# A change to a kernel

A Trainium2 kernel in raw Bass. Each change is traced through the code before it is run; then its result is given, and at the end why.

## The inputs

From the reference program:

~~~python
kernel_name = 'mk_decoder_postln_d1_seqx_r4_f5e23c'
~~~

The reference program's inputs, by name, type and shape:

~~~text
x: float32 [2, 1024, 256]
ctx_1024: float32 [2, 77, 256]
mask_Bx1xSxS2_fk0: float32 [2, 1, 1024, 77]
L0_attn_Wq: float32 [256, 256]
L0_attn_bq: float32 [256]
L0_attn_Wk: float32 [256, 256]
L0_attn_bk: float32 [256]
L0_attn_Wv: float32 [256, 256]
L0_attn_bv: float32 [256]
L0_attn_Wp: float32 [256, 256]
L0_attn_bp: float32 [256]
L0_xattn_Wq: float32 [256, 256]
L0_xattn_bq: float32 [256]
L0_xattn_Wk: float32 [256, 256]
L0_xattn_bk: float32 [256]
L0_xattn_Wv: float32 [256, 256]
L0_xattn_bv: float32 [256]
L0_xattn_Wo: float32 [256, 256]
L0_xattn_bo: float32 [256]
L0_ffn_Wg: float32 [256, 8]
L0_ffn_W1: float32 [8, 256, 512]
L0_ffn_b1: float32 [8, 512]
L0_ffn_W2: float32 [8, 512, 256]
L0_ffn_b2: float32 [8, 256]
~~~

## The kernel

This version passes the check below. Parts that the changes do not touch are left out, as marked.

~~~python
from contextlib import ExitStack
import concourse.bass as bass
from concourse import mybir
F32 = mybir.dt.float32
BF16 = mybir.dt.bfloat16
ALU = mybir.AluOpType
ACT = mybir.ActivationFunctionType
AX = mybir.AxisListType.X
P = 128
EPS = 1e-5
MASK_WEIGHT = 1000000.0
def decoder_layer(nc, x, ctx_in, mask, attn_w, attn_b, cross_w, cross_b, Wg, W1, b1, W2, b2, out):
    B, T, C = x.shape
    S2 = ctx_in.shape[1]
    H = 16
    DH = C // H
    CT = C // P
    NT = B * T // P
    TB = T // P
    E, _, HID = W1.shape
    HT = HID // P
    G = 4
    NG = H // G
    BLOCKS = B * NG
    HALF = 512
    UNITS = BLOCKS * (T // HALF)
    QT = HALF // P
    STACK = 6 * DH
    SCALE = float(DH) ** -0.5
    BLOCK_COLS = G * T
    with ExitStack() as scope:
        def sb(name, shape, dt=F32):
            return scope.enter_context(nc.sbuf_tensor(name, shape, dt))
        def sem(name):
            return scope.enter_context(nc.semaphore(name))
# ... lines 36 to 38 left out
        v_heads = dram("v_heads", (BLOCKS, T, G * 32), F32)
        shift_rows = dram("shift_rows", (2, 3 * G * QT, P), BF16)
        ROOM = B * T + P
        x_sorted = dram("x_sorted", (E * ROOM, C + 2), F32)
        y_token = dram("y_token", (2 * B * T + E * P, C), F32)
        big = sb("big", [P, 2 * BLOCKS * BLOCK_COLS], BF16)
        q_stack = big[:, 0:BLOCKS * BLOCK_COLS]
        k_stack = big[:, BLOCKS * BLOCK_COLS:]
        big_f = big[:].bitcast(F32)
        xt = sb("xt", [P, CT, B * T])
        probs = xt[:].rearrange("p a t -> p (a t)").rearrange("p (s q) -> p s q", q=HALF)
        v_ring = sb("v_ring", [P, 2, T // P, G * 32])
        number = sb("number", [P, NT], mybir.dt.int32)
        y = sb("y", [P, TB, BLOCKS, G * DH])
# ... lines 53 to 63 left out
        minus_one = sb("minus_one", [P, G * QT])
        mres = sb("mres", [P, 2, G * QT])
        m_rows = sb("m_rows", [P, 2, P], BF16)
        rsum = sb("rsum", [P, QT, G])
        head_mask = sb("head_mask", [P, P // DH])
        NS = 8
        bn = sb("bn", [P, NS, 6])
        mv = sb("mv", [P, NS, 2])
        std = sb("std", [P, NS])
        waited = sb("waited", [P, 2])
        shift = sb("shift", [P, NS])
# ... lines 75 to 81 stand in the diff
        psum = scope.enter_context(nc.psum_tensor("psum", [P, 8, 512], F32))
        pos = [0]
        def carve(n):
            pos[0] += n
            return big_f[:, pos[0] - n:pos[0]]
        w1_sb = carve(E * CT * HID).rearrange("p (e a h) -> p e a h", e=E, a=CT)
        q2t = carve(CT * B * T).rearrange("p (a t) -> p a t", a=CT)
        pt = carve(H * HALF).rearrange("p (h q) -> p h q", h=H)
        HB = P // DH
        k2bd = carve(B * CT * HB * S2).rearrange("p (b a k) -> p b a k", b=B, a=CT)
        v2 = carve(B * H * 32).rearrange("p (b h d) -> p b h d", b=B, h=H)
# ... lines 93 to 103 left out
        last_q, last_k = (BLOCKS - 1) * BLOCK_COLS // 2, (2 * BLOCKS - 1) * BLOCK_COLS // 2
# ... lines 105 to 111 left out
        wg_sb = carve(CT * E).rearrange("p (a e) -> p a e", a=CT)
        route = carve(8 * NT * E).rearrange("p (n t e) -> p n t e", n=8, t=NT)
        prob, others, first, second, chosen, before, weigh, logits = (route[:, i] for i in range(8))
# ... lines 115 to 119 left out
        earlier = carve(P)
        ones = carve(P)
# ... lines 122 to 135 left out
        xt_flat = xt[:].rearrange("p a t -> p (a t)")
# ... lines 137 to 149 left out
        s_ident, s_identb = sem("s_ident"), sem("s_identb")
        s_hm = sem("s_hm")
        ld_x, ld_w, ld_bias = sem("ld_x"), sem("ld_w"), sem("ld_bias")
        s_sign, s_bin = sem("s_sign"), sem("s_bin")
        s_ones = sem("s_ones")
        t_ready, t_evac = sem("t_ready"), sem("t_evac")
        qk_ready, hi_done, r_done, mid_done, lo_done = (sem(n) for n in ("qk_ready", "hi_done", "r_done", "mid_done", "lo_done"))
        part_stored = [sem(f"part_stored{i}") for i in range(4)]
        vp_ready, v_evac = sem("vp_ready"), sem("v_evac")
        v_stored = [sem(f"v_stored{i}") for i in range(2)]
        stack_loaded = sem("stack_loaded")
        v_loaded = [sem(f"v_loaded{i}") for i in range(2)]
        st_ready, exp_done, pv_done, o_copied = sem("st_ready"), sem("exp_done"), sem("pv_done"), sem("o_copied")
        sm_ready, sm_free, dve_own = sem("sm_ready"), sem("sm_free"), sem("dve_own")
        pool_own, parts_done = sem("pool_own"), sem("parts_done")
        rows_stored = sem("rows_stored")
        rows_loaded = [sem(f"rows_loaded{i}") for i in range(2)]
        x_biased = sem("x_biased")
        yt_ready, yt_evac, pj_ready, added, ln_done, xt_ready, xt_evac = (
            sem(n) for n in ("yt_ready", "yt_evac", "pj_ready", "added", "ln_done", "xt_ready", "xt_evac"))
        ld_ctx, c_ready, c_evac, kv_done = sem("ld_ctx"), sem("c_ready"), sem("c_evac"), sem("kv_done")
        q2_ready, q2_evac = sem("q2_ready"), sem("q2_evac")
        s2_ready, sc_done, mx_done, sub_done, exp2_done, ptr_ready, ptr_evac = (
            sem(n) for n in ("s2_ready", "sc_done", "mx_done", "sub_done", "exp2_done", "ptr_ready", "ptr_evac"))
        pv2_ready, o2_copied, ot_ready, y2_done = (sem(n) for n in ("pv2_ready", "o2_copied", "ot_ready", "y2_done"))
        mask_scaled, v2_ones = sem("mask_scaled"), sem("v2_ones")
        ld_w1, ld_w2, ld_wg = sem("ld_w1"), sem("ld_w2"), sem("ld_wg")
        s_upto, s_tri, s_fill, fill_known, fill_stored, tiles_known = (
            sem(n) for n in ("s_upto", "s_tri", "s_fill", "fill_known", "fill_stored", "tiles_known"))
        lg_ready, lg_sub, lg_exp, mask_ready, ranks_ready, placed, scattered = (
            sem(n) for n in ("lg_ready", "lg_sub", "lg_exp", "mask_ready", "ranks_ready", "placed", "scattered"))
        xs_loaded = [sem(f"xs_loaded{i}") for i in range(2)]
        xs_t, xst_evac, up_ready, hid_done, relu_done, down_ready, y_biased = (
            sem(n) for n in ("xs_t", "xst_evac", "up_ready", "hid_done", "relu_done", "down_ready", "y_biased"))
        ys_stored = [sem(f"ys_stored{i}") for i in range(2)]
        got = [sem(f"got{i}") for i in range(4)]
# ... lines 186 to 191 stand in the diff
        dest_done, bn_done, recip_done = sem("dest_done"), sem("bn_done"), sem("recip_done")
        out_stored, stats_done, sqrt_done = sem("out_stored"), sem("stats_done"), sem("sqrt_done")
        x_tok = x.rearrange("b (t p) c -> p (b t) c", p=P)
        out_tok = out.rearrange("b (t p) c -> p (b t) c", p=P)
        SM_UNIT = G * QT + 1
        SM_FIRST = 2 * G * QT + 1
        FIRST_MT = G * QT + 3
        MT_POS = 4
        def max_pos(i):
            return i if i < MT_POS else i + 1
        def sm_index(u, pos_):
            return u * SM_UNIT + (SM_FIRST + pos_)
        def sm_slot(q, pos_):
            return (SM_FIRST + q * SM_UNIT + pos_) % 2
        OT_ENTRY = 8
        def st_bank(i):
            return ST_BANK + (i if i < OT_ENTRY else i + 1) % 3
        ST_BANK, O_BANK = 4, 7
        def sm_tile(slot):
            return psum[:, 2 * slot:2 * slot + 2, :].rearrange("p a q -> p (a q)")
        def stack_ap(stack, n, rows, h, start, size):
            return stack[rows, bass.ds(n * BLOCK_COLS + (h * T + start), size)]
# ... lines 214 to 219 stand in the diff
        def _(sp):
            for g in range(4):
                sp.dma_start(x_sb[:, 4 * g:4 * g + 4, :], x_tok[:, 4 * g:4 * g + 4, :]).then_inc(ld_x, 16)
            for m, w in enumerate(attn_w + cross_w):
                sp.dma_start(w_raw[:, m], w.rearrange("(a p) c -> p a c", p=P)).then_inc(ld_w, 16)
            for i, b in enumerate((attn_b[0], attn_b[1], cross_b[0], cross_b[1])):
                sp.dma_start(bias_col[:, i, :], b.rearrange("(a p) -> p a", p=P),
                             allow_slow_non_contiguous=True).then_inc(ld_bias, 16)
            for i, b in enumerate((attn_b[2], attn_b[3])):
                sp.dma_start(bias_row[:, i, :], b.rearrange("(o c) -> o c", o=1).broadcast_to([P, C])).then_inc(ld_bias, 16)
            def store_parts(j):
# ... lines 231 to 237 stand in the diff
                sp.wait_ge(v_evac, j + 1)
                b, t0 = j // 4, j % 4 * 2 * P
                for k in range(2):
                    sp.dma_start(
                        v_heads[b * NG:(b + 1) * NG, t0 + k * P:t0 + (k + 1) * P, :].rearrange("g p c -> p g c"),
                        v_stage[:, j, k].rearrange("p (g h) d -> p g (h d)", g=NG)).then_inc(v_stored[j % 2], 16)
            by_block = qk_parts.rearrange("m j b (g h d) t -> m j (b g) d h t", g=NG, d=DH)
            def load_stacks(n):
                for m, stack, parts in ((0, q_stack, (0, 0, 0, 1, 1, 2)), (1, k_stack, (0, 1, 2, 0, 1, 0))):
                    for j, part in enumerate(parts):
                        sp.dma_start(stack_block(stack[DH * j:DH * (j + 1)], n).rearrange("d (h t) -> d h t", h=G),
# ... lines 249 to 251 left out
            for s in range(4):
                sp.wait_ge(part_stored[s], 32)
# ... lines 254 to 258 left out
            for s in range(4):
                sp.wait_ge(part_stored[s], 64)
# ... lines 261 to 265 left out
            def move_rows(n, q, u, pos_=MT_POS):
# ... lines 267 to 269 left out
                dst = q_stack[STACK:STACK + 3, bass.ds(n * BLOCK_COLS, BLOCK_COLS)].rearrange("p (h t) -> p h t", h=G)
# ... lines 271 to 278 left out
            sp.dma_start(q_stack[STACK:STACK + 3, 0:BLOCK_COLS].rearrange("p (h t) -> p h t", h=G)[:, :, 0:HALF],
# ... lines 280 to 293 left out
            with sp.Fori(1, BLOCKS - 2) as n:
                units(n)
            units(BLOCKS - 2, stacks=False)
            units(BLOCKS - 1, last=True, stacks=False)
# ... lines 298 to 301 left out
            for i, b in enumerate((cross_b[2], cross_b[3])):
                sp.dma_start(bias2_row[:, i, :], b.rearrange("(o c) -> o c", o=1).broadcast_to([P, C])).then_inc(ld_ctx, 16)
# ... lines 304 to 307 left out
            sp.dma_start(wg_sb, Wg.rearrange("(a p) e -> p a e", p=P)).then_inc(ld_wg, 16)
# ... lines 309 to 311 left out
            sp.dma_start(b2_rows, b2.rearrange("(o e) c -> o (e c)", o=1).broadcast_to([P, E * C])).then_inc(ld_w2, 16)
# ... lines 313 to 320 left out
            def load_tile(i, s):
                place = sp.value_load(tile_place[0:1, bass.ds(i, 1)], min_val=0, max_val=E * ROOM // P - 1)
                sp.dma_start(xs_in[:, s], x_sorted.rearrange("(n p) c -> n p c", p=P)[bass.ds(place, 1)].rearrange("o p c -> p (o c)")
# ... lines 324 to 345 left out
        def _(pool):
            own = [0]
            def link(ins):
                own[0] += 1
                ins.then_inc(pool_own, 1)
                pool.wait_ge(pool_own, own[0])
            link(nc.gpsimd.memset(ident[:], 0.0))
            nc.gpsimd.affine_select(out=ident[:], in_=ident[:], compare_op=ALU.not_equal, fill=1.0, base=0,
                                    pattern=[[-1, P]], channel_multiplier=1).then_inc(s_ident, 1)
            pool.wait_ge(s_ident, 1)
            nc.gpsimd.tensor_copy(ident_b[:], ident[:]).then_inc(s_identb, 1)
            nc.gpsimd.memset(v_stage[:, :, :, :, DH:32], 1.0).then_inc(v_ones, 1)
            link(nc.gpsimd.memset(head_mask[:], SCALE))
            link(nc.gpsimd.affine_select(out=head_mask[:], in_=head_mask[:], compare_op=ALU.is_ge, fill=0.0, base=0,
                                         pattern=[[-DH, P // DH]], channel_multiplier=1))
            nc.gpsimd.affine_select(out=head_mask[:], in_=head_mask[:], compare_op=ALU.is_ge, fill=0.0, base=DH - 1,
                                    pattern=[[DH, P // DH]], channel_multiplier=-1).then_inc(s_hm, 1)
            link(nc.gpsimd.memset(minus_one[:], -1.0))
# ... lines 364 to 370 stand in the diff
            for t in range(NT):
                nc.gpsimd.tensor_tensor(x_sb[:, t, :], x_sb[:, t, :], bias_row[:, 1, :], ALU.add).then_inc(x_biased, 1)
            def shifts(q, u, rounds, mt_done=None):
                pool.wait_ge(sm_free, mt_done)
                base = own[0]
                m, a, r = stat[:, q], mparts[:, q], mres[:, q]
                nc.gpsimd.tensor_tensor(a[:, 0], m, minus_one[:], ALU.mult).then_inc(pool_own, 1)
                pool.wait_ge(pool_own, rounds + 1)
                nc.gpsimd.tensor_tensor(r, m, a[:, 0], ALU.add).then_inc(pool_own, 1)
                pool.wait_ge(pool_own, rounds + 2)
                nc.gpsimd.tensor_tensor(a[:, 1], r, minus_one[:], ALU.mult).then_inc(pool_own, 1)
                pool.wait_ge(pool_own, rounds + 3)
                nc.gpsimd.tensor_tensor(r, r, a[:, 1], ALU.add).then_inc(pool_own, 1)
                pool.wait_ge(pool_own, rounds + 4)
                nc.gpsimd.tensor_tensor(a[:, 2], r, minus_one[:], ALU.mult).then_inc(parts_done, 1)
# ... lines 386 to 394 left out
            with pool.Fori(1, BLOCKS - 1) as n:
                block_shifts(n)
            own[0] = start + 8 + 8 * (BLOCKS - 1)
            pool.wait_ge(ld_ctx, 16 * (B + 3))
            pool.wait_ge(pv_done, 8 * (UNITS - 2))
            nc.gpsimd.tensor_scalar(mask_sb[:, :, :], mask_sb[:, :, :], -MASK_WEIGHT, None, ALU.mult).then_inc(mask_scaled, 1)
            nc.gpsimd.memset(v2[:, :, :, DH:32], 1.0).then_inc(v2_ones, 1)
            for t in range(NT):
                pool.wait_ge(xt_ready, t + 1)
                nc.gpsimd.tensor_tensor(x_sb[:, t, :], x_sb[:, t, :], bias2_row[:, 1, :], ALU.add).then_inc(x_biased, 1)
            for j in range(2 * NT):
                pool.wait_ge(mx_done, j + 1)
                nc.gpsimd.tensor_tensor(sc[:, j % 4], sc[:, j % 4],
                                        mx2[:, j % 4, :].unsqueeze(2).broadcast_to([P, HB, S2]), ALU.subtract).then_inc(sub_done, 1)
            pool.wait_ge(y2_done, 4 * NG)
            link(nc.gpsimd.iota(upto_i, [[1, 48]], base=0, channel_multiplier=0))
            nc.gpsimd.tensor_copy(upto, upto_i).then_inc(s_upto, 1)
            link(nc.gpsimd.memset(ones, 1.0))
            nc.gpsimd.affine_select(out=earlier, in_=ones, compare_op=ALU.is_ge, fill=0.0, base=-1,
                                    pattern=[[1, P]], channel_multiplier=-1).then_inc(s_tri, 1)
            link(nc.gpsimd.memset(fill, 0.0))
# ... lines 416 to 424 stand in the diff
                                                in_=x_ext[:, t, :], in_offset=None).then_inc(scattered, 16)
            def store_results(i, s):
                pool.wait_ge(y_biased, i + 1)
                if not (isinstance(i, int) and i == 0):
                    pool.wait_ge(ys_stored[1 - s], (i + s) * 8)
                if not (isinstance(i, int) and i == 0):
                    pool.wait_ge(store_turn, i)
                nc.gpsimd.tensor_tensor(waited[:, s:s + 1], minus_one[:, 0:1], minus_one[:, 0:1], ALU.add).then_inc(store_turn, 1)
                pool.indirect_dma_start(out=y_token[:, :], out_offset=bass.IndirectOffsetOnAxis(ap=dest[:, s:s + 1], axis=0),
                                        in_=y_out[:, s], in_offset=None).then_inc(ys_stored[s], 16)
            store_results(0, 0)
# ... lines 436 to 438 left out
            for t in range(NT):
                pool.wait_ge(scaled, t + 1)
                nc.gpsimd.tensor_tensor(x_sb[:, t, :], x_sb[:, t, :], gathered[:, t, 0], ALU.add).then_inc(first_added, 1)
        @block.scalar
        def _(act):
            act.wait_ge(ld_w, 16 * 8)
            nc.scalar.activation(w_bin[:, :, :, :], w_raw[:, 0:4], ACT.Sign).then_inc(s_sign, 1)
            act.wait_ge(ld_bias, 6 * 16)
            for k in range(16):
                act.wait_ge(t_ready, k + 1)
                if k < 8:
                    a, g = k // 4, k % 4
                    dst = xt[:, a, 512 * g:512 * (g + 1)]
                    src = psum[:, k % 4, :]
                else:
                    m = (k - 8 + 4) % 8
                    dst = wt[:, m]
                    src = psum[:, k % 4, :].rearrange("p (a o) -> p a o", a=CT)
# ... lines 457 to 473 stand in the diff
            def exps(n, q, first=False):
                u = n * 2 + q
                for kt in range(TB):
                    for h in range(G):
                        i = kt * G + h
                        act.wait_ge(st_ready, u * 32 + (i + 1))
                        if h == 0 and not (first and kt < 2):
                            act.wait_ge(pv_done, u * 8 + (kt - 1))
                        nc.scalar.activation(probs[:, kt % 2 * G + h, :], psum[:, st_bank(i), :], ACT.Exp,
                                             scale=SCALE).then_inc(exp_done, 1)
                    if kt == 0 and not first:
# ... lines 485 to 489 left out
            with act.Fori(1, BLOCKS - 1) as n:
                exps(n, 0)
                exps(n, 1)
            exps(BLOCKS - 1, 0)
            exps(BLOCKS - 1, 1)
# ... lines 495 to 500 left out
            def norm_apply(t, k):
                act.wait_ge(rstd_ready, k + 1)
                s = k % NS
                nc.scalar.activation(x_sb[:, t, :], x_sb[:, t, :], ACT.Identity, bias=shift[:, s:s + 1],
                                     scale=std[:, s:s + 1]).then_inc(ln_done, 1)
            def query_copy(j):
                ch, a = j // 2, j % 2
                act.wait_ge(q2_ready, j + 1)
                nc.scalar.activation(q2t[:, a, 512 * ch:512 * (ch + 1)], psum[:, 6 + a, :], ACT.Identity,
                                     bias=bias_col[:, 2, a:a + 1]).then_inc(q2_evac, 1)
            def proj_copies(stage):
                base = stage * NT
                for t in range(NT + (7 if stage else 11)):
                    if t < NT:
# ... lines 515 to 517 left out
                        nc.scalar.copy(yt[:, t % 2], psum[:, t % 2, 0:C].rearrange("p (a q) -> p a q", a=CT)).then_inc(yt_evac, 1)
                    if stage == 0 and t >= 12 and t % 2 == 0:
                        query_copy((t - 12) // 2)
                    if 7 <= t < NT + 7:
                        act.wait_ge(xt_ready, base + t - 6)
                        nc.scalar.copy(xt[:, :, (t - 7) * P:(t - 6) * P],
# ... lines 524 to 532 left out
            def pt_copies(j):
                c, tq, a = j // 8, j % 8 // 2, j % 2
                for s in range(2):
# ... lines 536 to 538 left out
                    nc.scalar.copy(pt[0:S2, a * HB + 4 * s:a * HB + 4 * s + 4, tq * P:(tq + 1) * P],
                                   psum[0:S2, 4 + s, :].rearrange("k (h q) -> k h q", h=4)).then_inc(ptr_evac, 1)
            def cross_out(c):
                for g in range(NG):
# ... lines 543 to 546 left out
                    nc.scalar.copy(o2_sb[:, g % 2], psum[:, 6 + g % 2, :]).then_inc(o2_copied, 1)
# ... lines 548 to 557 left out
            def xst_copy(i, s):
# ... lines 559 to 561 left out
                nc.scalar.copy(xst[:, s], psum[:, 6 + s, 0:C].rearrange("p (a q) -> p a q", a=CT)).then_inc(xst_evac, 1)
# ... lines 563 to 582 left out
            for t in range(NT + 4):
                if t < NT:
                    act.wait_ge(got[t // 4], 32)
                    nc.scalar.activation(gathered[:, t, 0], gathered[:, t, 0], ACT.Identity, scale=share1[:, t:t + 1]).then_inc(scaled, 1)
# ... lines 587 to 591 left out
        def _(dve):
            own = [0]
            def link(ins):
                own[0] += 1
                ins.then_inc(dve_own, 1)
                dve.wait_ge(dve_own, own[0])
            dve.wait_ge(ld_w, 16 * 8)
            link(nc.vector.tensor_reduce(alpha[:], w_raw[:, 0:4].rearrange("p m a c -> p (m a) c"), AX, ALU.add,
                                         apply_absolute_value=True))
            link(nc.vector.tensor_scalar(alpha[:], alpha[:], 1.0 / C, None, ALU.mult))
            dve.wait_ge(s_sign, 1)
            link(nc.vector.tensor_tensor(w_bin[:, :, :, :], w_bin[:, :, :, :], w_raw[:, 0:4], ALU.subtract))
            link(nc.vector.tensor_tensor(w_bin[:, :, :, :], w_bin[:, :, :, :], w_raw[:, 0:4], ALU.add))
            nc.vector.tensor_tensor(v_flat.rearrange("p (m c) -> p m c", c=C), v_flat.rearrange("p (m c) -> p m c", c=C),
                                    alpha[:].unsqueeze(2).broadcast_to([P, 8, C]), ALU.mult).then_inc(s_bin, 1)
# ... lines 607 to 613 stand in the diff
                    v_stage[:, j, :, :, 0:DH], psum[:, j % 4, :].rearrange("p (k h d) -> p k h d", k=2, h=H),
                    bias_row[:, 0, :].rearrange("p (h d) -> p h d", h=H).unsqueeze(1).broadcast_to([P, 2, H, DH]),
                    ALU.add).then_inc(v_evac, 1)
            for b in range(B):
                for j in range(8 * b, 8 * b + 8):
                    m, a = j // 4 % 2, j // 2 % 2
                    dve.wait_ge(hi_done, j + 1)
# ... lines 621 to 627 stand in the diff
                for j in range(4 * b, 4 * b + 4):
                    v_out(j)
            def row_max(q, i, k, slot, parts, last=None):
                dve.wait_ge(sm_ready, k + 1)
                if parts is not None:
                    dve.wait_ge(parts_done, parts)
                nc.vector.reduce_max(stat[:, q, i:i + 1], sm_tile(slot), AX).then_inc(sm_free, 1)
            def shift_row(q, k, slot):
                dve.wait_ge(sm_ready, k + 1)
                rows = psum[0:3 * G * QT, 2 * slot, :].bitcast(BF16)[:, 0:P]
                nc.vector.tensor_copy(m_rows[0:3 * G * QT, q], rows).then_inc(sm_free, 1)
            def normalise(n, q, u, bank, own_value):
# ... lines 640 to 644 left out
                nc.vector.tensor_tensor(dst.rearrange("p t n (h d) -> p t (n h) d", h=G), o[:, :, :, 0:DH],
                                        rsum[:].unsqueeze(3).broadcast_to([P, QT, G, DH]), ALU.mult).then_inc(normed, 1)
# ... lines 647 to 668 left out
            with dve.Fori(1, BLOCKS - 1) as n:
# ... lines 670 to 672 left out
            normalise(BLOCKS - 2, 1, UNITS - 3, OT_BANK, start + UNITS - 3)
# ... lines 674 to 676 left out
            normalise(BLOCKS - 1, 0, UNITS - 2, OT_BANK, start + UNITS - 2)
# ... lines 678 to 680 left out
            for a in range(CT):
                dve.wait_ge(c_ready, 2 + a)
                nc.vector.tensor_scalar(k2t[:, a], psum[:, 1 + a, 0:B * S2].rearrange("p (b k) -> p b k", b=B),
                                        bias_col[:, 3, a:a + 1], None, ALU.add).then_inc(c_evac, 1)
            dve.wait_ge(c_evac, 1 + CT)
            dve.wait_ge(s_hm, 1)
            for b in range(B):
                for a in range(CT):
                    nc.vector.tensor_tensor(k2bd[:, b, a].rearrange("p (h k) -> p h k", h=HB),
                                            k2t[:, a, b].unsqueeze(1).broadcast_to([P, HB, S2]),
                                            head_mask[:].unsqueeze(2).broadcast_to([P, HB, S2]), ALU.mult).then_inc(kv_done, 1)
            for b in range(B):
                dve.wait_ge(c_ready, 2 + CT + b)
                nc.vector.tensor_tensor(v2[0:S2, b, :, 0:DH], psum[0:S2, (3, 0)[b], 0:C].rearrange("p (h d) -> p h d", h=H),
                                        bias2_row[0:S2, 0, :].rearrange("p (h d) -> p h d", h=H), ALU.add).then_inc(kv_done, 1)
            dve.wait_ge(normed, UNITS - 1)
            normalise(BLOCKS - 1, 1, UNITS - 1, ST_BANK, start + UNITS - 1)
            own[0] = start + UNITS
            def norms(stage, last_step, add, also=None):
                base = stage * NT
                for t in range(last_step + 1):
# ... lines 702 to 712 left out
                    if t < NT:
                        add(t, base + t)
# ... lines 715 to 718 left out
                    if 3 <= t < NT + 3:
# ... lines 720 to 722 left out
                        nc.vector.scalar_tensor_tensor(out=shift[:, s:s + 1], in0=mv[:, s, 0:1], scalar=-1.0,
                                                       in1=std[:, s:s + 1], op0=ALU.mult, op1=ALU.mult).then_inc(rstd_ready, 1)
                    if also is not None:
                        also(t)
            def add_projected(t, k):
                dve.wait_ge(pj_ready, k + 1)
                dve.wait_ge(x_biased, k + 1)
                nc.vector.tensor_tensor(x_sb[:, t, :], x_sb[:, t, :], psum[:, 2 + t % 2, 0:C], ALU.add).then_inc(added, 1)
            norms(0, NT + 2, add_projected)
            dve.wait_ge(mask_scaled, 1)
            def cross_scores(j):
# ... lines 734 to 737 left out
                nc.vector.tensor_tensor(
                    out=sc[:, j % 4].rearrange("p (b h) k -> p b h k", b=2),
                    in0=psum[:, 2 * (j % 2):2 * (j % 2) + 2, 0:HB // 2 * S2].rearrange("p b (h k) -> p b h k", k=S2),
                    in1=mask_sb[:, t, :].unsqueeze(1).unsqueeze(1).broadcast_to([P, 2, HB // 2, S2]),
                    op=ALU.add).then_inc(sc_done, 1)
                dve.wait_ge(sc_done, j + 1)
                nc.vector.reduce_max(mx2[:, j % 4, :], sc[:, j % 4], AX).then_inc(mx_done, 1)
            def cross_norm(c):
                for g in range(NG):
# ... lines 747 to 750 left out
                    o = psum[:, 4 + g % 2, :].rearrange("p (t h d) -> p t h d", t=QT, h=G)
                    link(nc.vector.reciprocal(rsum[:], o[:, :, :, DH]))
                    b, half = c // 2, c % 2
                    nc.vector.tensor_tensor(y[:, half * QT:(half + 1) * QT, b * NG + g, :].rearrange("p t (h d) -> p t h d", h=G),
                                            o[:, :, :, 0:DH], rsum[:].unsqueeze(3).broadcast_to([P, QT, G, DH]), ALU.mult).then_inc(y2_done, 1)
            for j in range(2 * NT + LAG):
                if j < 2 * NT:
                    cross_scores(j)
                if j >= LAG and (j - LAG) % 8 == 7:
                    cross_norm((j - LAG) // 8)
            number_of = e_rows[:, 0].unsqueeze(1)
# ... lines 762 to 778 stand in the diff
                        link(nc.vector.tensor_scalar(x_ext[:, ts, C + 1], row_a[:, ts], -1.0, float(E), ALU.mult, ALU.add))
                        link(nc.vector.scalar_tensor_tensor(out=others[:, ts], in0=one[:, ts], scalar=-3e38, in1=values_[:, ts],
# ... lines 781 to 802 stand in the diff
            total, tiles, ends, other = (e_rows[:, i] for i in range(4))
            link(nc.vector.tensor_tensor(total, upto_row[:, NT], upto_row[:, 0], ALU.subtract))
            link(nc.vector.tensor_scalar(total, total, 1.0 / P, None, ALU.mult))
            begun = many[:, :, 0:NT]
            link(nc.vector.tensor_tensor(begun, bc(total, NT), upto[:, 0:NT].unsqueeze(1).broadcast_to([P, E, NT]), ALU.is_gt))
            link(nc.vector.reduce_sum(tiles, begun, AX))
            a, z = tiles, ends
            step = 1
            while step < E:
                link(nc.vector.tensor_copy(z[:, 0:step], a[:, 0:step]))
                link(nc.vector.tensor_tensor(z[:, step:], a[:, step:], a[:, 0:E - step], ALU.add))
                a, z = z, (other if z is ends else ends)
                step *= 2
            link(nc.vector.tensor_scalar(row_c[:, 0:1], a[:, E - 1:E], -1.0, None, ALU.add))
            tile_no = real[:, 0:SLOT_TILES]
            link(nc.vector.tensor_tensor(tile_no, upto[:, 0:SLOT_TILES], row_c[:, 0:1].broadcast_to([P, SLOT_TILES]), ALU.min))
            of_tile = many.rearrange("p a b -> p (a b)")[:, 0:SLOT_TILES * (E - 1)].rearrange("p (i e) -> p i e", e=E - 1)
            link(nc.vector.tensor_tensor(of_tile, a[:, 0:E - 1].unsqueeze(1).broadcast_to([P, SLOT_TILES, E - 1]),
# ... lines 821 to 823 left out
            link(nc.vector.tensor_scalar(starts, tiles, -1.0, float(ROOM // P), ALU.mult, ALU.add))
            link(nc.vector.tensor_tensor(of_tile, of_tile, starts[:, 0:E - 1].unsqueeze(1).broadcast_to([P, SLOT_TILES, E - 1]), ALU.mult))
            link(nc.vector.reduce_sum(tile_row[:, 0:SLOT_TILES], of_tile, AX))
            link(nc.vector.tensor_tensor(tile_row[:, 0:SLOT_TILES], tile_row[:, 0:SLOT_TILES], tile_no, ALU.add))
# ... lines 828 to 832 left out
            link(nc.vector.tensor_tensor(prob, prob, bc(row_a), ALU.mult))
            for one, top in ((first, top1), (second, top2)):
                link(nc.vector.tensor_tensor(weigh, one, prob, ALU.mult))
                link(nc.vector.reduce_sum(top, weigh, AX))
            link(nc.vector.tensor_tensor(row_a, top1, top2, ALU.add))
            link(nc.vector.reciprocal(row_a, row_a))
            link(nc.vector.tensor_tensor(share1, top1, row_a, ALU.mult))
            link(nc.vector.tensor_tensor(share2, top2, row_a, ALU.mult))
            def up_bias(i, s):
# ... lines 842 to 845 left out
                nc.vector.tensor_tensor(hid[:, s], psum[:, s, :].rearrange("p (a q) -> p a q", a=HT),
                                        b1_col[:, bass.ds(e, 1), :].rearrange("p o a -> p (o a)").unsqueeze(2).broadcast_to([P, HT, P]),
                                        ALU.add).then_inc(hid_done, 1)
# ... lines 849 to 853 left out
            def note(i, s):
# ... lines 855 to 859 left out
                nc.vector.scalar_tensor_tensor(out=noted[:, s:s + 1], in0=of_two[:, s:s + 1], scalar=-float(B * T),
                                               in1=xs_in[:, s, C:C + 1], op0=ALU.mult, op1=ALU.add).then_inc(dest_noted, 1)
            def down_bias(i, s):
# ... lines 863 to 868 left out
                nc.vector.tensor_tensor(y_out[:, s], psum[:, 4 + s, 0:C], b2_rows[:, bass.ds(e * C, C)], ALU.add).then_inc(y_biased, 1)
# ... lines 870 to 898 left out
            def add_second(t, k):
                dve.wait_ge(first_added, t + 1)
                nc.vector.scalar_tensor_tensor(out=x_sb[:, t, :], in0=gathered[:, t, 1], scalar=share2[:, t:t + 1],
                                               in1=x_sb[:, t, :], op0=ALU.mult, op1=ALU.add).then_inc(added, 1)
            norms(2, NT + 2, add_second)
        @block.tensor
        def _(pe):
# ... lines 906 to 927 left out
            for b in range(B):
                for j in range(8 * b, 8 * b + 8):
                    m, o, ch = j // 4 % 2, j // 2 % 2, j % 2
                    if j >= 4:
                        pe.wait_ge(r_done, j - 3)
                    t0 = b * T + ch * HALF
                    for a in range(CT):
                        mm = pe.matmul(psum[:, 4 + j % 4, :], wt[:, m, a, o * P:(o + 1) * P], xt[:, a, t0:t0 + HALF],
                                       start=(a == 0), stop=(a == CT - 1))
                    mm.then_inc(qk_ready, 1)
                for j in range(4 * b, 4 * b + 4):
                    if j >= 4:
                        pe.wait_ge(v_evac, j - 3)
                    for k in range(2):
                        t0 = (2 * j + k) * P
                        for a in range(CT):
                            mm = pe.matmul(psum[:, j % 4, k * C:(k + 1) * C], xt[:, a, t0:t0 + P], wt[:, 2, a, :],
                                           start=(a == 0), stop=(a == CT - 1))
                    mm.then_inc(vp_ready, 1)
            def max_tile(n, i, k, slot, free):
# ... lines 948 to 951 left out
                for c in range(T // 512):
                    mm = pe.matmul(psum[:, 2 * slot + c, :], stack_ap(q_stack, n, slice(0, STACK), h, q * HALF + t * P, P),
                                   stack_ap(k_stack, n, slice(0, STACK), h, c * 512, 512), start=True, stop=True)
# ... lines 955 to 967 left out
            def scores(n, q, kt, first, heads):
# ... lines 969 to 971 left out
                for h in heads:
# ... lines 973 to 978 left out
                        pe.wait_ge(exp_done, u * 32 + (back + 1))
                    pe.matmul(psum[:, st_bank(i), :], stack_ap(k_stack, n, slice(0, STACK + 3), h, kt * P, P),
                              stack_ap(q_stack, n, slice(0, STACK + 3), h, q * HALF, HALF), start=True, stop=True).then_inc(st_ready, 1)
            def values(n, q, kt, first):
                u = n * 2 + q
                pe.wait_ge(exp_done, u * 32 + (4 * kt + 4))
                if kt == 0:
                    pe.wait_ge(v_loaded[q], n * 16 + 16)
                    if not first:
                        pe.wait_ge(o_copied, u)
                for h in range(G):
# ... lines 990 to 999 stand in the diff
                    if u == 1 and i == 3:
                        shift_tile(0, FIRST_MT, FIRST_MT % 2, 1)
                    k = u * G * QT + i + (1 if u == 1 and i >= 3 else 0)
                    max_tile(0, i, k, k % 2, k - 1 if k >= 2 else None)
            def context(step):
                if step == 0:
                    pe.wait_ge(sm_free, sm_index(UNITS - 2, 0) + 1)
                    pe.wait_ge(ld_ctx, 16 * (B + 3))
                    for a in range(CT):
                        for b in range(B):
                            mm = pe.transpose(psum[:, 0, (a * B + b) * S2:(a * B + b + 1) * S2], ctx_sb[0:S2, b, a * P:(a + 1) * P],
                                              ident[0:S2, 0:S2])
                elif step <= CT:
                    o = step - 1
# ... lines 1014 to 1017 left out
                else:
                    b = step - 1 - CT
# ... lines 1020 to 1022 left out
            def unit_pe(n, q, first=False, maxima=True, rows=True, with_context=False):
# ... lines 1024 to 1031 left out
                for kt in range(TB):
                    if kt == 2 and rows:
                        pos_ = MT_POS if maxima else 0
                        shift_tile(1 - q, sm_index(u, pos_), sm_slot(q, pos_), u + 2)
                    if with_context and 2 <= kt < 3 + CT + B:
                        context(kt - 2)
                    maxima_of(2 * kt)
                    scores(n, q, kt, first, (0, 1))
                    maxima_of(2 * kt + 1)
                    scores(n, q, kt, first, (2, 3))
                    if kt == 1 and not first:
                        out_tile(u - 1, ST_BANK + OT_ENTRY % 3, u * 32 + (OT_ENTRY - 2))
                    if kt >= 1:
# ... lines 1045 to 1050 stand in the diff
                unit_pe(n, 0)
                unit_pe(n, 1)
            unit_pe(BLOCKS - 1, 0, maxima=False)
            unit_pe(BLOCKS - 1, 1, maxima=False, rows=False, with_context=True)
            values(BLOCKS - 1, 1, TB - 1, False)
            out_tile(UNITS - 1, ST_BANK, 32 * UNITS - 2)
            def project(stage):
                base, m = stage * NT, 3 + 4 * stage
                if stage == 0:
                    pe.wait_ge(sm_free, sm_index(UNITS - 2, 0) + 1)
                    pe.wait_ge(normed, UNITS)
# ... lines 1062 to 1094 left out
            def queries(j):
                ch, o = j // 2, j % 2
                pe.wait_ge(xt_evac, 4 * ch + 4)
                if j >= 2:
                    pe.wait_ge(q2_evac, j - 1)
                for a in range(CT):
                    mm = pe.matmul(psum[:, 6 + o, :], wt[:, 4, a, o * P:(o + 1) * P], xt[:, a, 512 * ch:512 * (ch + 1)],
                                   start=(a == 0), stop=(a == CT - 1))
                mm.then_inc(q2_ready, 1)
            def router(step):
                if 8 <= step < NT + 8:
                    t = step - 8
# ... lines 1107 to 1125 stand in the diff
            pe.wait_ge(v2_ones, 1)
            def cross_s(j):
                t, a = j // 2, j % 2
                if j >= 2:
                    pe.wait_ge(sc_done, j - 1)
                n_ = HB // 2 * S2
                for s in range(2):
                    mm = pe.matmul(psum[:, 2 * (j % 2) + s, 0:n_], q2t[:, a, t * P:(t + 1) * P],
                                   k2bd[:, t // TB, a, s * n_:(s + 1) * n_], start=True, stop=True)
                mm.then_inc(s2_ready, 1)
            def cross_t(j):
# ... lines 1137 to 1231 left out
def kernel(**inputs):
# ... lines 1233 to 1241 left out
    def group(prefix, names):
        return [a[f"L0_{prefix}_{n}"] for n in names]
# ... lines 1244 to 1249 left out
~~~

## The check

Each version is built for the chip and then run in the instruction-level simulator with its race detector on. The run must end, and the outputs must be finite and agree with the reference within bounds. A version can fail by a data race, a semaphore race, a deadlock, NaN or inf, wrong values, a read of memory that it has not written, or a refusal by the build. The simulator fills memory that was never written with NaN and refuses most reads of bytes that still belong to an earlier tile.

## Change 1, to the kernel above

~~~diff
--- before.py
+++ after.py
@@ -75,7 +75,10 @@
         y_flat = y[:].rearrange("p t n c -> p (t n c)")
         w_raw = y_flat.rearrange("p (m a c) -> p m a c", m=8, a=CT)
         resid = y_flat[:, 0:1024].rearrange("p (s q) -> p s q", s=2)
-        split = y_flat[:, 1024:4096].bitcast(BF16).rearrange("p (s j q) -> p s j q", s=4, j=3)
+        split_y = y_flat[:, 1024:4096].bitcast(BF16).rearrange("p (s j q) -> p s j q", s=4, j=3)
+        split_k = k_stack[:, BLOCKS // 2 * BLOCK_COLS:][:, 0:10 * 3 * 512].rearrange("p (s j q) -> p s j q", s=10, j=3)
+        def split(j):
+            return split_y[:, j % 14] if j % 14 < 4 else split_k[:, j - 4]
         v_flat = v_ring[:].rearrange("p s k c -> p (s k c)")
         w_bin = v_flat.rearrange("p (m a c) -> p m a c", m=4, a=CT)
         v_stage = q_stack[:, BLOCKS // 2 * BLOCK_COLS:].bitcast(F32).rearrange("p (s k h d) -> p s k h d", s=NT // 2, k=2, h=H)
@@ -186,6 +189,7 @@
         b1_turned, b1_there, w1_taken = sem("b1_turned"), sem("b1_there"), sem("w1_taken")
         turned, normed = sem("turned"), sem("normed")
         v_ones = sem("v_ones")
+        more_ones = sem("more_ones")
         store_turn = sem("store_turn")
         scaled, first_added, rstd_ready, dest_noted, compared = (
             sem(n) for n in ("scaled", "first_added", "rstd_ready", "dest_noted", "compared"))
@@ -214,6 +218,9 @@
         def stack_block(rows, n):
             return rows[:, bass.ds(n * BLOCK_COLS, BLOCK_COLS)]
         LAG = 3
+        GROUPS = [(0, 2), (2, 4)] + [(t, t + 4) for t in range(4, NT, 4)]
+        def rank_step(g):
+            return GROUPS[g][1] + (8 if g < 2 else 9)
         STACK_LOADS = 2 * 6 * 16
         block = scope.enter_context(nc.Block())
         @block.sync
@@ -231,7 +238,7 @@
                 b, m, a, ch = j // 8, j // 4 % 2, j // 2 % 2, j % 2
                 sp.wait_ge(lo_done, j + 1)
                 sp.dma_start(qk_parts[m, :, b, a * P:(a + 1) * P, ch * HALF:(ch + 1) * HALF].rearrange("j o t -> o j t"),
-                             split[:, j % 4]).then_inc(part_stored[j % 4], 16)
+                             split(j)).then_inc(part_stored[j % 4], 16)
             def store_v(j):
                 if j == 0:
                     sp.wait_ge(v_ones, 1)
@@ -364,7 +371,7 @@
             link(nc.gpsimd.memset(mparts[:], 0.0))
             link(nc.gpsimd.iota(number[:], [[P, NT]], base=B * T, channel_multiplier=1))
             link(nc.gpsimd.tensor_copy(x_ext[:, :, C], number[:]))
-            nc.gpsimd.memset(k_stack[STACK:STACK + 3, :], 1.0).then_inc(s_ones, 1)
+            nc.gpsimd.memset(k_stack[STACK:STACK + 3, 0:BLOCKS // 2 * BLOCK_COLS], 1.0).then_inc(s_ones, 1)
             pool.wait_ge(s_ones, 1)
             pool.wait_ge(t_ready, 8)
             pool.wait_ge(ld_bias, 6 * 16)
@@ -416,9 +423,9 @@
             link(nc.gpsimd.iota(fill_id, [[P, E]], base=2 * B * T, channel_multiplier=1))
             link(nc.gpsimd.tensor_copy(fill[:, :, C], fill_id))
             nc.gpsimd.memset(fill[:, :, C + 1], -1.0).then_inc(s_fill, 1)
-            for g in range(NT // 4):
+            for g, (t0, t1) in enumerate(GROUPS):
                 pool.wait_ge(placed, g + 1)
-                for t in range(4 * g, 4 * g + 4):
+                for t in range(t0, t1):
                     for k in range(2):
                         pool.indirect_dma_start(out=x_sorted[:, :],
                                                 out_offset=bass.IndirectOffsetOnAxis(ap=places[:, k, t:t + 1], axis=0),
@@ -457,17 +464,22 @@
                 nc.scalar.copy(dst, src).then_inc(t_evac, 1)
             def mid(j):
                 act.wait_ge(r_done, j + 1)
-                nc.scalar.copy(split[:, j % 4, 1], resid[:, j % 2]).then_inc(mid_done, 1)
+                nc.scalar.copy(split(j)[:, 1], resid[:, j % 2]).then_inc(mid_done, 1)
             for j in range(16):
                 m, a = j // 4 % 2, j // 2 % 2
                 act.wait_ge(qk_ready, j + 1)
-                if j >= 4:
-                    act.wait_ge(part_stored[j % 4], 16 * (j // 4))
-                nc.scalar.activation(split[:, j % 4, 0], psum[:, 4 + j % 4, :], ACT.Identity,
+                if j >= 14:
+                    act.wait_ge(part_stored[(j - 14) % 4], 16)
+                nc.scalar.activation(split(j)[:, 0], psum[:, 4 + j % 4, :], ACT.Identity,
                                      bias=bias_col[:, m, a:a + 1]).then_inc(hi_done, 1)
                 if j >= 1:
                     mid(j - 1)
             mid(15)
+            for s in range(4):
+                act.wait_ge(part_stored[s], 64)
+            act.wait_ge(s_ones, 1)
+            rest = slice(BLOCKS // 2 * BLOCK_COLS, BLOCKS * BLOCK_COLS)
+            nc.scalar.copy(k_stack[STACK:STACK + 3, rest], k_stack[STACK:STACK + 3, 0:BLOCKS // 2 * BLOCK_COLS]).then_inc(more_ones, 1)
             def copy_o(u):
                 act.wait_ge(pv_done, u * 8 + 8)
                 nc.scalar.copy(o_sb[:], psum[:, O_BANK, :]).then_inc(o_copied, 1)
@@ -607,7 +619,7 @@
             dve.wait_ge(ld_bias, 6 * 16)
             def lo(j):
                 dve.wait_ge(mid_done, j + 1)
-                nc.vector.tensor_tensor(split[:, j % 4, 2], resid[:, j % 2], split[:, j % 4, 1], ALU.subtract).then_inc(lo_done, 1)
+                nc.vector.tensor_tensor(split(j)[:, 2], resid[:, j % 2], split(j)[:, 1], ALU.subtract).then_inc(lo_done, 1)
             def v_out(j):
                 dve.wait_ge(vp_ready, j + 1)
                 nc.vector.tensor_tensor(
@@ -621,7 +633,7 @@
                     if j >= 2:
                         dve.wait_ge(lo_done, j - 1)
                     nc.vector.scalar_tensor_tensor(out=resid[:, j % 2], in0=psum[:, 4 + j % 4, :], scalar=bias_col[:, m, a:a + 1],
-                                                   in1=split[:, j % 4, 0], op0=ALU.add, op1=ALU.subtract).then_inc(r_done, 1)
+                                                   in1=split(j)[:, 0], op0=ALU.add, op1=ALU.subtract).then_inc(r_done, 1)
                     if j >= 8 * b + 1:
                         lo(j - 1)
                 lo(8 * b + 7)
@@ -762,17 +774,18 @@
             def bc(v, n=E):
                 return v.unsqueeze(2).broadcast_to([P, v.shape[1], n])
             def choose(g):
-                ts = slice(4 * g, 4 * g + 4)
+                t0, t1 = GROUPS[g]
+                ts, n = slice(t0, t1), t1 - t0
                 if g == 0:
                     dve.wait_ge(s_upto, 1)
                     link(nc.vector.tensor_scalar(e_rows[:, 0], upto[:, 0:E], -1.0, float(E), ALU.mult, ALU.add))
                     link(nc.vector.tensor_scalar(upto_row[:, 0], upto[:, 0:E], float(ROOM), None, ALU.mult))
-                dve.wait_ge(lg_ready, 4 * g + 4)
-                link(nc.vector.tensor_copy(logits[:, ts], psum[:, 6 + g % 2, 0:4 * E].rearrange("p (t e) -> p t e", e=E)))
+                dve.wait_ge(lg_ready, t1)
+                link(nc.vector.tensor_copy(logits[:, ts], psum[:, 6 + g % 2, 0:n * E].rearrange("p (t e) -> p t e", e=E)))
                 for values_, one, top in ((logits, first, best), (others, second, row_b)):
                     link(nc.vector.reduce_max(top[:, ts], values_[:, ts], AX))
                     link(nc.vector.tensor_tensor(one[:, ts], values_[:, ts], bc(top[:, ts]), ALU.is_equal))
-                    link(nc.vector.tensor_tensor(one[:, ts], one[:, ts], number_of.broadcast_to([P, 4, E]), ALU.mult))
+                    link(nc.vector.tensor_tensor(one[:, ts], one[:, ts], number_of.broadcast_to([P, n, E]), ALU.mult))
                     link(nc.vector.reduce_max(row_a[:, ts], one[:, ts], AX))
                     link(nc.vector.tensor_tensor(one[:, ts], one[:, ts], bc(row_a[:, ts]), ALU.is_equal))
                     if one is first:
@@ -781,22 +794,24 @@
                                                             op0=ALU.mult, op1=ALU.add))
                 nc.vector.tensor_tensor(chosen[:, ts], first[:, ts], second[:, ts], ALU.add).then_inc(mask_ready, 1)
             def place(g):
-                ts = slice(4 * g, 4 * g + 4)
+                t0, t1 = GROUPS[g]
+                ts, n = slice(t0, t1), t1 - t0
                 dve.wait_ge(ranks_ready, g + 1)
-                for t in range(4 * g, 4 * g + 4):
+                for t in range(t0, t1):
                     link(nc.vector.tensor_tensor(upto_row[:, t + 1], upto_row[:, t],
-                                                 psum[:, 6 + g % 2, (8 + t % 4) * E:(9 + t % 4) * E], ALU.add))
+                                                 psum[:, 6 + g % 2, (8 + t - t0) * E:(9 + t - t0) * E], ALU.add))
                 link(nc.vector.tensor_tensor(before[:, ts], upto_row[:, ts],
-                                             psum[:, 6 + g % 2, 4 * E:8 * E].rearrange("p (t e) -> p t e", e=E), ALU.add))
+                                             psum[:, 6 + g % 2, 4 * E:(4 + n) * E].rearrange("p (t e) -> p t e", e=E), ALU.add))
                 for one, where in ((first, place1), (second, place2)):
                     link(nc.vector.tensor_tensor(weigh[:, ts], one[:, ts], before[:, ts], ALU.mult))
                     link(nc.vector.reduce_sum(where[:, ts], weigh[:, ts], AX))
                 nc.vector.tensor_copy(places[:, :, ts], rows[:, 5:7, ts]).then_inc(placed, 1)
             def router(t):
-                if 11 <= t < NT + 11 and (t - 11) % 4 == 0:
-                    choose((t - 11) // 4)
-                if t >= 13 and (t - 13) % 4 == 0:
-                    place((t - 13) // 4)
+                for g, (_, t1) in enumerate(GROUPS):
+                    if t == t1 + 7:
+                        choose(g)
+                    if t == rank_step(g):
+                        place(g)
             norms(1, NT + 9, add_projected, router)
             nc.vector.tensor_copy(fill_row, upto_row[:, NT]).then_inc(fill_known, 1)
             nc.vector.tensor_tensor(prob, logits, bc(best), ALU.subtract).then_inc(lg_sub, 1)
@@ -990,10 +1005,8 @@
                     mm = pe.matmul(psum[32 * h:32 * h + 32, O_BANK, :], v_ring[:, q, kt, 32 * h:32 * h + 32],
                                    probs[:, kt % 2 * G + h, :], start=(kt == 0), stop=(kt == TB - 1))
                 mm.then_inc(pv_done, 1)
-            pe.wait_ge(r_done, 16)
             pe.wait_ge(v_evac, 8)
             pe.wait_ge(stack_loaded, STACK_LOADS)
-            pe.wait_ge(s_ones, 1)
             for u in range(2):
                 max_q[0] = u
                 for i in range(G * QT):
@@ -1045,6 +1058,9 @@
                         values(n, q, kt - 1, first)
                     elif not first:
                         values(n if q else n - 1, 1 - q, TB - 1, False)
+            pe.wait_ge(r_done, 16)
+            pe.wait_ge(s_ones, 1)
+            pe.wait_ge(more_ones, 1)
             unit_pe(0, 0, first=True)
             unit_pe(0, 1)
             with pe.Fori(1, BLOCKS - 1) as n:
@@ -1107,19 +1123,21 @@
                     if t == 0:
                         pe.wait_ge(ld_wg, 16)
                     pe.wait_ge(xt_evac, NT + t + 1)
-                    if t >= 8 and t % 4 == 0:
-                        pe.wait_ge(placed, t // 4 - 1)
+                    g, t0 = [(g, a) for g, (a, z) in enumerate(GROUPS) if a <= t < z][0]
+                    if g >= 2 and t == t0:
+                        pe.wait_ge(placed, g - 1)
                     for a in range(CT):
-                        mm = pe.matmul(psum[:, 6 + t // 4 % 2, t % 4 * E:(t % 4 + 1) * E], xt[:, a, t * P:(t + 1) * P], wg_sb[:, a, :], start=(a == 0), stop=(a == CT - 1))
+                        mm = pe.matmul(psum[:, 6 + g % 2, (t - t0) * E:(t - t0 + 1) * E], xt[:, a, t * P:(t + 1) * P], wg_sb[:, a, :], start=(a == 0), stop=(a == CT - 1))
                     mm.then_inc(lg_ready, 1)
-                if step >= 13 and (step - 13) % 4 == 0:
-                    g = (step - 13) // 4
-                    pe.wait_ge(mask_ready, g + 1)
-                    if g == 0:
-                        pe.wait_ge(s_tri, 1)
-                    four = chosen[:, 4 * g:4 * g + 4].rearrange("p t e -> p (t e)")
-                    pe.matmul(psum[:, 6 + g % 2, 4 * E:8 * E], earlier, four, start=True, stop=True)
-                    pe.matmul(psum[:, 6 + g % 2, 8 * E:12 * E], ones, four, start=True, stop=True).then_inc(ranks_ready, 1)
+                for g, (t0, t1) in enumerate(GROUPS):
+                    if step == rank_step(g):
+                        n = t1 - t0
+                        pe.wait_ge(mask_ready, g + 1)
+                        if g == 0:
+                            pe.wait_ge(s_tri, 1)
+                        of_group = chosen[:, t0:t1].rearrange("p t e -> p (t e)")
+                        pe.matmul(psum[:, 6 + g % 2, 4 * E:(4 + n) * E], earlier, of_group, start=True, stop=True)
+                        pe.matmul(psum[:, 6 + g % 2, 8 * E:(8 + n) * E], ones, of_group, start=True, stop=True).then_inc(ranks_ready, 1)
             project(0)
             pe.wait_ge(q2_evac, 8)
             pe.wait_ge(kv_done, B * CT + B)
~~~

### Trace

1. The hunks, in order.
 - `split` becomes a function. `split_y` has the 4 old slots in `y`, and `split_k` has 10 slots in the upper half of `k_stack`.
 - A semaphore `more_ones` is added.
 - `GROUPS` and `rank_step` are added for the router.
 - The SP store reads `split(j)` and still signals `part_stored[j % 4]`.
 - The Pool memset of the ones rows shrinks to the lower half of `k_stack`.
 - The Pool scatter loops over `GROUPS`.
 - ACT `mid` and hi use `split(j)`, and the reuse wait becomes `if j >= 14: part_stored[(j - 14) % 4], 16`. Waits for 64 and a copy of the ones follow.
 - DVE lo and residual use `split(j)`.
 - DVE `choose`, `place` and `router` use groups.
 - PE moves the waits on `r_done` and `s_ones` and adds one on `more_ones`.
 - The PE router uses groups in banks 6 and 7.

2. Sizes. `j // 4` picks the batch for V and each j covers 2P tokens, so T = 1024. Bias row reshapes and 16 parts (8 per b) give B = 2, NT = 16, C = 256, BLOCKS = 8 and BLOCK_COLS = 4096. The upper half of `k_stack` has 16384 bf16 columns, and `split_k` takes 10*3*512 = 15360, so it fits. Slots: j = 0..3 give `split_y` 0..3. j = 4..13 give `split_k` 0..9. j = 14 and 15 give `j % 14` = 0 and 1, hence `split_y` 0 and 1. Only two slots are reused: j = 14 over j = 0, and j = 15 over j = 1.

3. Do stack loads overwrite `split_k`? Blocks 4..7 sit in the upper half and belong to b = 1, so their data needs stores 8..15. SP has `sp.wait_ge(part_stored[s], 64)` for all four s, the full total of four stores each. The exact load calls are left out, but loading blocks 4..7 before that wait would already lack their source. No fault is visible.

4. Ones rows. Pool writes rows 96..98, columns 0..16383. ACT copies them to the upper half after `part_stored[s], 64` for each s and `act.wait_ge(s_ones, 1)`. The total 64 is everything, so all stores that read `split_k` have landed. DVE's `lo` and residual reads of these slots precede `lo_done`, which SP waited on before each store. The start partition 96 and 3 rows match the old memset. Stack loads write rows 0..95 only. PE waits for `s_ones` and `more_ones` before `unit_pe(0, 0)`, the first reader of rows 96..98. The early maxima use `slice(0, STACK)`. This closes.

5. `r_done` moved on PE. The early maxima write banks 2*slot and 2*slot+1, so banks 0..3, which `pe.wait_ge(v_evac, 8)` frees. Banks 4..7 are first rewritten by `unit_pe`, after `r_done, 16`. ACT's read for hi precedes `hi_done`, and DVE's residual follows it. This closes.

6. The reuse wait on ACT. Old code: for j >= 4, `act.wait_ge(part_stored[j % 4], 16 * (j // 4))` before writing the slot. Thus store j + 4 could not be issued until store j had signalled in full: the hi of j + 4 comes before `lo_done` j + 5, which SP needs. At most one store was in flight per semaphore.
 New code: for j = 4..13 there is no wait. Store 0 is issued after `lo_done` 1 and store 4 after `lo_done` 5, both with `then_inc(part_stored[0], 16)`. Does anything hold store 4 until store 0 lands? `store_parts` prints only `sp.wait_ge(lo_done, j + 1)`. DVE's `lo` waits on `mid_done`, ACT's `mid` on `r_done`, PE on `r_done, j - 3`. None touches `part_stored`.

7. Is SP's own wait for 32 an ordering for ACT? SP waits for 32 on each semaphore before the later loads. It needs stores 0..7 issued beforehand, so stores 0 and 4 are both out before it. It does not separate store 4 from store 0. Nor does ACT at j = 14 follow it: its input is `qk_ready` 15, from PE after `r_done` 11, from DVE after `hi_done` 11 and `lo_done` 9, from ACT itself. Compute can reach j = 14 whatever SP's stores do after issue.

8. Hand run at j = 14: `act.wait_ge(part_stored[0], 16)`. Stores 0 and 4 may both be in flight, each adding 16. The value 16 can come from store 4 alone, or from a mix. The Trainium skill's DMA page says two DMAs in flight sharing one semaphore let a wait pass before the earlier one has landed, and that completion is not FIFO per issuing engine. So 16 does not prove that store 0 has finished reading `split_y[:, 0]`, which ACT then overwrites. The same applies at j = 15 with stores 1 and 5 on `part_stored[1]`. The wait would be sound only at the full total of what may be outstanding. The waits for 32 and 64 are such totals; 16 is not.

9. Router groups. `GROUPS` = (0,2), (2,4), (4,8), (8,12), (12,16). Choose steps (t1 + 7) are 9, 11, 15, 19, 23 and rank steps are 10, 12, 17, 21, 25. `norms(1, NT + 9, ...)` runs to 25. The logits of t come at step t + 8, so the last of a group comes at t1 + 7. Bank reuse: g = 2 starts at step 12 and waits for `placed` 1, made at DVE step 10. g = 3 at step 16 waits for 2, made at 12. g = 4 at step 20 waits for 3, made at 17. There is no cycle in these steps. Counts: `ranks_ready` and `placed` reach 5, and Pool waits `g + 1`. Columns `(4 + n) * E` and `(8 + t - t0) * E` match in PE and DVE. This closes.

10. Weighing. Capacity, the ones copy, the moved PE waits and the router hold. The part left standing is `act.wait_ge(part_stored[(j - 14) % 4], 16)`, which unordered increments of stores j - 14 and j - 10 can meet. A data race on `split_y` would be its consequence, but the ambiguity lies in the semaphore itself, and it is met on any schedule since no order between the two stores exists. The forecast is a semaphore race.

Verdict before the run: it fails with a semaphore race (chance of passing: 12 in 100).

### Result

The version failed with a semaphore race.

~~~text
SemaphoreRace: Activation (I-1199) waits for semaphore $116 part_stored0 >= 16, which can be met by SP (I-71) (incremented it to 16) and also by SP (I-71) (incremented it to 16), SP (I-79) (incremented it to 32), SP (I-103) (incremented it to 48): on hardware the wait may pass after either.
~~~

## Trying a fix

Step 8 found this: I-1199 is the wait at j = 14 for `part_stored0` >= 16; I-71 and I-79 are stores 0 and 4, I-103 likely store 8. The wait must ask for 32, the total SP also waits for; j = 15 shares the line.

~~~diff
--- before.py
+++ after.py
@@ -470,5 +470,5 @@
                 act.wait_ge(qk_ready, j + 1)
                 if j >= 14:
-                    act.wait_ge(part_stored[(j - 14) % 4], 16)
+                    act.wait_ge(part_stored[(j - 14) % 4], 32)
                 nc.scalar.activation(split(j)[:, 0], psum[:, 4 + j % 4, :], ACT.Identity,
                                      bias=bias_col[:, m, a:a + 1]).then_inc(hi_done, 1)
~~~

The count 32 needs both stores of the first batch on each semaphore, so the old slot has been read. SP likely issues stores 8 and later only after its own wait for 32, which orders them after the counted increments. If left-out lines issue store 8 earlier, the race stays. No deadlock follows, since stores 0 to 7 need only `lo_done` 8. The remaining risk is a fault hidden elsewhere in the large change. Chance of passing: 80 in 100.

The patched version passed the check.

The run confirms that 32 removes the race at both reused slots; it was not run on a chip. The patch cures the fault, provided SP issues stores 8 and up after its own wait for 32, a guess at left-out lines that the pass supports. "The wait must ask for 32" is too strong: separate semaphores for stores 0 and 1 would also do. It gives up the overlap of stores 4 and 5 with the hi writes of j = 14 and 15.

## Why change 1 failed

The deciding rule comes from the message, and the Trainium skill's DMA page supports it: two DMAs in flight on one semaphore can fill the count before the earlier one has landed. Before the change, `if j >= 4:` with `16 * (j // 4)` kept each later store on a semaphore from being issued before the previous one had counted in full.

On a chip ACT could overwrite `split_y` slot 0 while store 0 still reads it, giving wrong parts in `qk_parts` (not run).

The trace in hindsight. Step 8 decided it, on step 6's finding that nothing holds store 4 back for store 0. The message goes up to 48, so a third store can also be counted, where step 8 named two; its finding about 16 stands. Its "sound only at the full total of what may be outstanding" is too strong: 32 is not the total of the three stores in the message, yet the wait for 32 passed, because an increment that the wait does not count is safe when it is ordered after the increments that the wait counts, or after the wait. The patched version keeps the router groups, the ones copy and the moved PE waits, and its pass agrees with the closings of steps 3, 4, 5 and 9. Steps 3 and 7 placed SP's waits around loads and stores whose calls are left out. The `split_y` data race named in step 10 as a consequence is gone with the wait for 32.

To carry over. When a ring of DMA source slots grows but its semaphores do not, list every store that can be outstanding on the same semaphore at each reuse wait. For a wait on that semaphore to free the slot, the awaited value must count the store that read the slot, and every increment that it does not count must be ordered after the wait or after the increments that it counts. Separate semaphores for stores that are not ordered also do.
